# Attention phase of the graph layer: GpSimd's share of the value weighting moves to VectorE, with the matching semaphore counts

A Trainium2 kernel in raw Bass, reviewed for correctness before it was run.

## The reference

~~~python
import numpy as np
import jax
import jax.numpy as jnp
def _softmax(x, axis=-1):
    return jax.nn.softmax(x, axis=axis)
def _gelu(x):
    return jax.nn.gelu(x, approximate=True)
def _silu(x):
    return jax.nn.silu(x)
def _sigmoid(x):
    return jax.nn.sigmoid(x)
def _layernorm(x, axis=-1, eps=1e-05):
    m = jnp.mean(x, axis=axis, keepdims=True)
    v = jnp.var(x, axis=axis, keepdims=True)
    return (x - m) / jnp.sqrt(v + eps)
def _scatter_add(tgt, idx, src, axis=0):
    return tgt.at[idx].add(src)
def _segment_sum(src, seg, n):
    return jax.ops.segment_sum(src, seg, n)
kernel_name = 'mk_gnn_resnorm_d1_gnn_r8_f27491'
def setup_inputs(seed: int=0):
    np.random.seed(seed)
    _w = jnp.asarray
    def _rec_inputs():
        import jax
        import jax.numpy as jnp
        _gk = jax.random.key(seed)
        x = -0.0003019 + 1 * jax.random.normal(jax.random.fold_in(_gk, 1), (6250, 512), jnp.float32)
        _s = jax.random.randint(jax.random.fold_in(_gk, 2), (50000,), 0, 6250, jnp.int32)
        _d = jax.random.randint(jax.random.fold_in(_gk, 3), (50000,), 0, 6250, jnp.int32)
        _loop = jnp.arange(6250, dtype=jnp.int32)
        src = jnp.concatenate([_s, _d, _loop])
        dst = jnp.concatenate([_d, _s, _loop])
        _o = jnp.argsort(dst, stable=True)
        src = src[_o]
        dst = dst[_o]
        return (x, src, dst)
    x, src, dst = _rec_inputs()
    def _L0_gnn_setup():
        import jax, jax.numpy as jnp
        import numpy as np
        N_NODES = 5000
        N_EDGES = 80000
        DIM_H = 512
        N_HEADS = 8
        D_HEAD = DIM_H // N_HEADS
        def _exphormer_attn(x, edge_index, Wq, Wk, Wv):
            N, D = x.shape
            H, d = (N_HEADS, D_HEAD)
            Q = (x @ Wq).reshape(N, H, d)
            K = (x @ Wk).reshape(N, H, d)
            V = (x @ Wv).reshape(N, H, d)
            src, dst = (edge_index[0], edge_index[1])
            scale = np.float32(1.0 / np.sqrt(d))
            score = jnp.einsum('ehd,ehd->eh', K[src], Q[dst]) * scale
            score = jnp.exp(jnp.clip(score, -5.0, 5.0))[..., None]
            msg = V[src] * score
            wV = jax.ops.segment_sum(msg, dst, num_segments=N)
            Z = jax.ops.segment_sum(score, dst, num_segments=N)
            return (wV / (Z + 1e-06)).reshape(N, D)
        key = jax.random.key(seed)
        ks = jax.random.split(key, 8)
        x = jax.random.normal(ks[0], (N_NODES, DIM_H), dtype=jnp.float32)
        edge_index = jax.random.randint(ks[1], (2, N_EDGES), 0, N_NODES, dtype=jnp.int32)
        virt_h = jax.random.normal(ks[2], (1, DIM_H), dtype=jnp.float32)
        virt_edge_index = jnp.zeros((2, 1), dtype=jnp.int32)
        s = 1.0 / np.sqrt(DIM_H)
        Wq = jax.random.normal(ks[3], (DIM_H, DIM_H), dtype=jnp.float32) * s
        Wk = jax.random.normal(ks[4], (DIM_H, DIM_H), dtype=jnp.float32) * s
        Wv = jax.random.normal(ks[5], (DIM_H, DIM_H), dtype=jnp.float32) * s
        bn_gamma = jnp.ones((DIM_H,), dtype=jnp.float32)
        bn_beta = jnp.zeros((DIM_H,), dtype=jnp.float32)
        return {'x': x, 'edge_index': edge_index, 'virt_h': virt_h, 'virt_edge_index': virt_edge_index, 'Wq': Wq, 'Wk': Wk, 'Wv': Wv, 'bn_gamma': bn_gamma, 'bn_beta': bn_beta}
    _L0_gnn_all = _L0_gnn_setup()
    _L0_gnn_in = {k: v for k, v in _L0_gnn_all.items() if k in ('virt_h', 'virt_edge_index', 'Wq', 'Wk', 'Wv', 'bn_gamma', 'bn_beta')}
    del _L0_gnn_all
    return {'x': x, 'src': src, 'dst': dst, 'L0_gnn_virt_h': _L0_gnn_in['virt_h'], 'L0_gnn_virt_edge_index': _L0_gnn_in['virt_edge_index'], 'L0_gnn_Wq': _L0_gnn_in['Wq'], 'L0_gnn_Wk': _L0_gnn_in['Wk'], 'L0_gnn_Wv': _L0_gnn_in['Wv'], 'L0_gnn_bn_gamma': _L0_gnn_in['bn_gamma'], 'L0_gnn_bn_beta': _L0_gnn_in['bn_beta']}
def reference(x, src, dst, L0_gnn_virt_h, L0_gnn_virt_edge_index, L0_gnn_Wq, L0_gnn_Wk, L0_gnn_Wv, L0_gnn_bn_gamma, L0_gnn_bn_beta):
    import jax
    import jax.numpy as jnp
    def _L0_gnn_ref(x, edge_index, virt_h, virt_edge_index, Wq, Wk, Wv, bn_gamma, bn_beta):
        import jax, jax.numpy as jnp
        import numpy as np
        N_NODES = 5000
        N_EDGES = 80000
        DIM_H = 512
        N_HEADS = 8
        D_HEAD = DIM_H // N_HEADS
        def _exphormer_attn(x, edge_index, Wq, Wk, Wv):
            N, D = x.shape
            H, d = (N_HEADS, D_HEAD)
            Q = (x @ Wq).reshape(N, H, d)
            K = (x @ Wk).reshape(N, H, d)
            V = (x @ Wv).reshape(N, H, d)
            src, dst = (edge_index[0], edge_index[1])
            scale = np.float32(1.0 / np.sqrt(d))
            score = jnp.einsum('ehd,ehd->eh', K[src], Q[dst]) * scale
            score = jnp.exp(jnp.clip(score, -5.0, 5.0))[..., None]
            msg = V[src] * score
            wV = jax.ops.segment_sum(msg, dst, num_segments=N)
            Z = jax.ops.segment_sum(score, dst, num_segments=N)
            return (wV / (Z + 1e-06)).reshape(N, D)
        h_attn = _exphormer_attn(x, edge_index, Wq, Wk, Wv)
        h = x + h_attn
        mean = jnp.mean(h, axis=0)
        var = jnp.mean(jnp.square(h - mean), axis=0)
        return (h - mean) * jax.lax.rsqrt(var + 1e-05) * bn_gamma + bn_beta
    edge_index = jnp.stack([src, dst])
    x = _layernorm(x + _L0_gnn_ref(x, edge_index, L0_gnn_virt_h, L0_gnn_virt_edge_index, L0_gnn_Wq, L0_gnn_Wk, L0_gnn_Wv, L0_gnn_bn_gamma, L0_gnn_bn_beta), axis=-1)
    return x
_drawn_inputs = setup_inputs
def setup_inputs(seed=0):
    import zlib
    import numpy as np
    out = dict(_drawn_inputs(seed))
    spreads = {'L0_gnn_bn_gamma': (1.0, 0.2), 'L0_gnn_bn_beta': (0.0, 0.1)}
    factors = {}
    for name, (base, spread) in spreads.items():
        noise = np.random.default_rng([zlib.crc32(name.encode()), seed]).standard_normal(out[name].shape)
        drawn = base * np.exp(spread * noise) if base else spread * noise
        out[name] = jnp.asarray(drawn.astype(out[name].dtype))
    for name, factor in factors.items():
        out[name] = (out[name] * factor).astype(out[name].dtype)
    return out
~~~

## The kernel before

This version passed the check below.

Parts that the change does not touch are left out, as marked.

~~~python
from contextlib import ExitStack
import concourse.bass as bass
from concourse import mybir
F32 = mybir.dt.float32
BF16 = mybir.dt.bfloat16
I32 = mybir.dt.int32
F32R = mybir.dt.float32r
U32 = mybir.dt.uint32
ALU = mybir.AluOpType
ACT = mybir.ActivationFunctionType
AX = mybir.AxisListType
P = 128
N_NODES, DIM, HEADS = 6250, 512, 8
D_HEAD = DIM // HEADS
N_EDGES = 106250
TILES = -(-N_NODES // P)
ROWS = TILES * P
BLOCKS = -(-N_EDGES // P)
BLOCKS_IN = BLOCKS + 1
STAIRS = BLOCKS + TILES - 1
PAIRS = -(-STAIRS // 2)
VISITS = 2 * PAIRS
VTILES = -(-(VISITS + 1) // P)
VCOLS = VTILES * P
RING = 8
ROUNDS = PAIRS // RING
IDX_PAIRS = 2
DIGITS_AT = 36
LB_PAIRS = 2
CHUNKS = DIM // P
SKIP = 65536.0
KEEP, X_RING, FIRST_X = 36, 4, 4
LOADS = 8
SQ_RING = 7
X_SLOTS = 6
FIVE, POOL_PLACES, ACT_SCALES = 5, 35, (39, 41, 43, 45, 47)
RZ_EARLY, SCALED_EARLY, ADDED_EARLY = 40, 5, 3
XB_RING, XB_AHEAD = 4, 2
ACT_HEADS = 4
POOL_HEADS = 1
PE_HEAD, ACT_HEAD, DVE_HEAD, POOL_HEAD = 104, 152, 208, 84
BITS = 7
AGG = DIM + HEADS
KVW = 2 * DIM + HEADS
HALF = AGG // 2
X_EARLY = FIRST_X + 4 * X_SLOTS
VBODY = 2 * RING
LCOLS = VCOLS + P
MASKS = -(-(VISITS + VBODY - 2) // VBODY)
LAST_ROWS = N_NODES - (TILES - 1) * P
def wait(eng, sem, value):
    if not (isinstance(value, int) and value <= 0):
        eng.wait_ge(sem, value)
def wait_apart(eng, sem, value):
# ... lines 55 to 58 left out
def first_pass(p):
    return KEEP + p // 4 if p % 4 == 3 or p == TILES - 1 else p - p // 4
def pool_adds(p):
    return p % FIVE in (1, 3) and p < POOL_PLACES
def x_in_kv(kv, t, n=1):
    slot, first = (t - FIRST_X) // 4, (t - FIRST_X) % 4
    return kv[:, slot, :, :].rearrange("p a n -> p (a n)")[:, first * DIM:(first + n) * DIM]
def project(nc, block, xT, x, wq, wk, wv, beta, edges, dlast, xb_d, kv_d, q_d, t_d, cnt_d, lb_d, nb_d, tabs, kv, first, soft):
    src_t, bits_row, cnt_row, ident = tabs
    lb, nb, q_tile, zeros, less, eps = first
    DUOS = TILES // 2
    LAST = DUOS - 1
    LONE = TILES - 1
    SIDE = 3 * DIM // 2
    KLEFT = SIDE - DIM
    DEEP = CHUNKS // 2
    X_DUOS = 3
    with ExitStack() as ctx:
        def sb(name, shape, dt):
            return ctx.enter_context(nc.sbuf_tensor(name, shape, dt))
        def sem(name):
            return ctx.enter_context(nc.semaphore(name))
# ... lines 81 to 88 left out
        places = ctx.enter_context(nc.psum_tensor("places", [P, 4, 2 * DIM], F32))
        def spare(row, width, dt=F32, parts=P):
            flat = kv[0:parts, :, :, :].rearrange("p s a n -> p (s a n)")[:, row * KVW:row * KVW + width]
            return flat if dt is F32 else flat.bitcast(dt)
        dl, k128, ends = spare(0, BLOCKS_IN, I32), spare(1, BLOCKS_IN, I32), spare(2, BLOCKS_IN)
        below = spare(3, VCOLS)
# ... lines 95 to 133 left out
        TABLE_DUO = 12
# ... lines 135 to 261 left out
        def _(pe):
            def product(out, left, right, fresh=True, told=True):
                for c in range(DEEP):
                    for cols in (slice(0, DIM), slice(DIM, SIDE)):
                        last = pe.matmul(out[:, cols], left[:, c, :], right[:, c, cols], start=fresh and c == 0,
                                         stop=c == DEEP - 1, skip_group_check=True)
                if told:
                    last.then_inc(s_prod, 1)
            def by_sum(g, n, k):
                pe.wait_ge(s_sums, 4 * g + k)
                wait(pe, s_wt, k if g == 0 else 0)
                product(place(g, n), s_sb[:, g % 2, k - 1, :, :], t_sb[:, k - 1, :, :])
            pe.wait_ge(s_x[X_DUOS - 1], 16)
# ... lines 275 to 280 left out
            for g in range(LAST):
# ... lines 282 to 312 left out
                pe.wait_ge(s_kc, g + 2)
                wait(pe, s_wt, 4 if g == 0 else 0)
                product(place(g, 4), a_part(g, 1, 1), t_sb[:, 3, :, :])
                pe.wait_ge(s_u, 3 * g + 1)
# ... lines 317 to 338 left out
        def _(act):
            def digits_after(n):
                return [BITS - 1 - (n - 21)] if 21 <= n < 21 + BITS else []
            def sign(b):
                act.wait_ge(s_digit, BITS - b)
# ... lines 344 to 368 left out
        def _(dve):
# ... lines 370 to 386 left out
            def x_sums(g):
                dve.wait_ge(s_x[g % X_DUOS], duo_x(g))
                if g > 1:
                    dve.wait_ge(s_prod, made(g - 2, 7))
                s1, s2, s3, s4 = (s_sb[:, g % 2, n, :, :] for n in range(4))
                dve.tensor_tensor(s1, a_part(g, 1, 0), a_part(g, 1, 1), ALU.add).then_inc(s_sums, 1)
                dve.wait_ge(s_sums, 4 * g + 1)
                dve.tensor_tensor(s2, s1, a_part(g, 0, 0), ALU.subtract).then_inc(s_sums, 1)
                dve.tensor_tensor(s3, a_part(g, 0, 0), a_part(g, 1, 0), ALU.subtract).then_inc(s_sums, 1)
                dve.wait_ge(s_sums, 4 * g + 2)
                dve.tensor_tensor(s4, a_part(g, 0, 1), s2, ALU.subtract).then_inc(s_sums, 1)
            def split(q, scores, n, done, stored):
                wait(dve, done, stored)
# ... lines 400 to 488 left out
                if g == TABLE_DUO:
                    dve.wait_ge(s_tr, 1)
                    dve.tensor_copy(src_t[:, :], place(g, 1)[:, 0:VCOLS]).then_inc(s_trc, 1)
                dve.wait_ge(s_prod, made(g, 2))
                dve.wait_ge(s_p1, g + 1)
                dve.tensor_tensor(u2[:, :], place(g, 1)[:, 0:SIDE], p1[:, :], ALU.add).then_inc(s_u, 1)
                tables(3 * g)
                dve.wait_ge(s_prod, made(g, 3))
                split(q_a, place(g, 0)[:, 0:DIM], 2 * g + 1, s_qa, 16 * g)
                dve.wait_ge(s_prod, made(g, 4))
                dve.wait_ge(s_u, 3 * g + 1)
                dve.tensor_tensor(u3[:, :], place(g, 2)[:, 0:SIDE], u2[:, :], ALU.add).then_inc(s_u, 1)
                if g + 1 < LAST:
                    x_sums(g + 1)
                tables(3 * g + 1)
                dve.wait_ge(s_prod, made(g, 5))
                dve.tensor_tensor(u4[:, :], place(g, 3)[:, 0:SIDE], u2[:, :], ALU.add).then_inc(s_u, 1)
                wait(dve, s_kvb, 16 * g)
                dve.wait_ge(s_u, 3 * g + 2)
                dve.tensor_tensor(kv_b[:, KLEFT:2 * DIM], place(g, 3)[:, 0:SIDE], u3[:, :],
                                  ALU.add).then_inc(s_c22, 1)
                tables(3 * g + 2)
                dve.wait_ge(s_prod, made(g, 6))
                dve.tensor_tensor(c21[:, :], u3[:, 0:DIM], place(g, 4)[:, 0:DIM], ALU.subtract).then_inc(s_c21, 1)
                dve.tensor_tensor(kv_b[:, 0:KLEFT], u3[:, DIM:SIDE], place(g, 4)[:, DIM:SIDE],
                                  ALU.subtract).then_inc(s_c21, 1)
                dve.wait_ge(s_c21, 2 * g + 1)
                split(q_b, c21[:, :], 2 * g + 2, s_qb, 16 * g)
                dve.wait_ge(s_prod, made(g, 7))
                dve.wait_ge(s_kva, 16 * (g + 1))
                dve.wait_ge(s_u, 3 * g + 3)
                dve.tensor_tensor(kv_a[:, KLEFT:2 * DIM], place(g, 5)[:, 0:SIDE], u4[:, :],
                                  ALU.add).then_inc(s_c12, 1)
            dve.wait_ge(s_prod, made(LAST, 4))
            split(q_a, place(LAST, 2)[:, 0:DIM], 2 * LAST + 1, s_qa, 16 * LAST)
            dve.wait_ge(s_prod, made(LAST, 5))
            split(q_b, place(LAST, 2)[:, DIM:2 * DIM], 2 * LAST + 2, s_qb, 16 * LAST)
            dve.wait_ge(s_prod, made(LAST, 6))
            split(q_c, place(LAST, 3)[:, 0:DIM], 2 * LAST + 3, s_qa, 0)
def attend(nc, block, kv_d, q_d, lb_d, nb_d, xb_d, tabs, agg, rz, kv, first, x_first, s_first, s_slots, soft):
    lb, nb, q_tile, zeros, less, eps = first
    src_t, bits_row, cnt_row, ident = tabs
    with ExitStack() as ctx:
        def sb(name, shape, dt):
            return ctx.enter_context(nc.sbuf_tensor(name, shape, dt))
        def ps(name, shape, dt):
            return ctx.enter_context(nc.psum_tensor(name, shape, dt))
        def sem(name):
            return ctx.enter_context(nc.semaphore(name))
        def sems(name):
            return [sem(f"{name}{s}") for s in range(RING)]
        idx = sb("idx", [P, RING, 2], I32)
        mm_sb = sb("mm_sb", [P, RING // 2, 2, 4 * P], F32R)
        raw = sb("raw", [P, RING, 2, HEADS], F32)
        idle = sb("idle", [P, 1], F32)
        acc = ps("acc", [P, 2, 2 * DIM], F32)
        mm_ps = ps("mm_ps", [P, 2, 4 * P], F32)
        q_ps = ps("q_ps", [P, 2, DIM], F32)
        s_g = [soft[f"s_g{s}"] for s in range(RING)]
        s_mul, s_red, s_clip, s_exp = sems("s_mul"), sems("s_red"), sems("s_clip"), sems("s_exp")
        s_v, s_seg = sems("s_v"), [soft[f"s_seg{s}"] for s in range(RING)]
        s_mm = [sem(f"s_mm{n}") for n in range(RING // 2)]
        s_t_first, s_w = sem("s_t_first"), sem("s_w")
        s_lb = [soft[f"s_lb{g}"] for g in range(RING // LB_PAIRS)]
        s_idx = [sem(f"s_idx{g}") for g in range(RING // IDX_PAIRS)]
        s_nb, s_q = soft["s_nb"], soft["s_q"]
        s_qx, s_evc, s_evict = (soft[n] for n in ("s_qx", "s_evc", "s_evict"))
        s_rz = soft["s_rz_early"]
        POOL_LAG, GATHER_LAG = 5, 6
        LOOKAHEAD, LAG = 4, 3
        def pipeline(eng, step, head):
            for q in range(-LOOKAHEAD, RING):
                step(q, q % RING, 1 + q // RING)
            with nc.Fori(1, ROUNDS - 1, engines=[eng.engine], head_slot={eng.engine: head}) as i:
                for s in range(RING):
                    step(i * RING + s, s, i + 1)
            for q in range((ROUNDS - 1) * RING, PAIRS + LAG):
                step(q, q % RING, q // RING + 1)
        def there(q):
            return not isinstance(q, int) or 0 <= q < PAIRS
        def unsignalled(q):
            return not isinstance(q, int) or q < PAIRS - RING
        def at(s, fills, ahead):
            return (s + ahead) % RING, fills + (s + ahead) // RING
        def follow(eng, tiles):
            now, before = eng.alloc_register("mask_now"), eng.alloc_register("mask_before")
            regs = [eng.alloc_register(f"tile_{n}") for n in range(tiles)]
            for r in (now, *regs):
                eng.reg_mov(r, 0)
            def fetch(mask):
                eng.reg_mov(before, now)
                if not isinstance(mask, int) or mask < MASKS:
                    eng.reg_load(now, bits_row[0:1, bass.ds(mask, 1)])
            def bit(k, earlier=False):
                mask = eng.snap(before if earlier else now, min_val=0, max_val=2 ** VBODY - 1)
                return (mask >> k) & 1
            fetch(0)
            return regs, fetch, bit
        def one_hot(s, u, by_node):
            n = 2 * (s % 2) + u
            return mm_sb[:, s // 2, by_node, n * P:(n + 1) * P]
        def heads(ap):
            return ap.rearrange("p a (h d) -> p a h d", d=D_HEAD)
        def weigh(eng, s, first, n):
            v = heads(kv[:, s, :, DIM:2 * DIM])[:, :, first:first + n, :]
            w = kv[:, s, :, 2 * DIM + first:2 * DIM + first + n].unsqueeze(3).broadcast_to([P, 2, n, D_HEAD])
            return eng.tensor_tensor(v, v, w, ALU.mult)
        @block.sync
        def _(sp):
            def load(t):
                sp.dma_start(q_tile[:, bass.ds(t % 2, 1), :].rearrange("p a n -> p (a n)"),
                             q_d[bass.ds(t * P, P), :]).then_inc(s_q, 16)
            sp.wait_ge(soft["s_tb"], 48)
            sp.wait_ge(soft["s_qa"], 16 * (TILES // 2 + 1))
            sp.wait_ge(soft["s_qb"], 16 * (TILES // 2))
            with sp.Fori(2, TILES) as t:
                used = sp.value_load(cnt_row[0:1, bass.ds(t - 2, 1)], min_val=1, max_val=VISITS)
                wait_apart(sp, s_qx, (used + 1) >> 1)
                sp.wait_ge(s_q, 16 * t)
                load(t)
            for t in range(FIRST_X):
                sp.dma_start(x_first[:, t, :], xb_d[t * P:(t + 1) * P, :]).then_inc(s_first, 16)
            for s in range(X_SLOTS):
                t = FIRST_X + 4 * s
                sp.wait_ge(s_seg[s], 1)
                sp.dma_start(x_in_kv(kv, t, 4).rearrange("p (t n) -> p t n", n=DIM),
                             xb_d[t * P:(t + 4) * P, :].rearrange("(t p) n -> p t n", p=P)).then_inc(s_slots, 16)
        @block.gpsimd
        def _(pool):
            def index(q, s, fills):
                last = s + IDX_PAIRS - 1
                wait_apart(pool, s_g[last], 32 * (fills - 1))
                pool.tensor_copy(idx[:, s:last + 1, :].rearrange("p a n -> p (a n)"),
                                 src_t[:, bass.ds(2 * q, 2 * IDX_PAIRS)]).then_inc(s_idx[s // IDX_PAIRS], 1)
            def gather(q, s, fills, u):
                if u == 0:
                    if s % IDX_PAIRS == 0:
                        wait_apart(pool, s_idx[s // IDX_PAIRS], fills)
                pool.indirect_dma_start(kv[:, s, u, 0:2 * DIM], None, kv_d,
                                        bass.IndirectOffsetOnAxis(idx[:, s, u:u + 1], 0),
                                        bounds_check=N_NODES - 1, oob_is_err=False
                                        ).then_inc(s_g[s], 16)
            def step(q, s, fills):
                p = q - POOL_LAG
                sp, fp = at(s, fills, -POOL_LAG)
                if there(q):
                    wait_apart(pool, s_w, q + 1 - GATHER_LAG)
                if there(q):
                    gather(q, s, fills, 0)
                if there(q + 2) and s % IDX_PAIRS == IDX_PAIRS - 2:
                    index(q + 2, *at(s, fills, 2))
                if there(q):
                    gather(q, s, fills, 1)
                if s % 2 and there(p):
                    wait_apart(pool, s_exp[sp], fp)
                    weigh(pool, sp, HEADS - POOL_HEADS, POOL_HEADS).then_inc(s_v[sp], 1)
            pool.wait_ge(soft["s_trc"], 1)
            index(0, 0, 1)
            pool.wait_ge(soft["s_kva"], 16 * (TILES // 2 + 1))
            pool.wait_ge(soft["s_kvb"], 16 * (TILES // 2 + 1))
            for s in range(RING):
                step(s, s, 1)
            with nc.Fori(1, ROUNDS, engines=[pool.engine], head_slot={pool.engine: POOL_HEAD}) as i:
                for s in range(RING):
                    step(i * RING + s, s, i + 1)
            for q in range(ROUNDS * RING, PAIRS + POOL_LAG):
                step(q, q % RING, q // RING + 1)
        @block.vector
        def _(dve):
            def ready(value):
                return value if isinstance(value, int) else dve.snap(dve.to_reg(value))
            def step(q, s, fills):
                (s1, f1), (s2, f2) = at(s, fills, -1), at(s, fills, -2)
                gathered, rows_of_q = ready(32 * fills), ready(q + 1)
                if there(q):
                    dve.wait_ge(s_g[s], gathered)
                    dve.wait_ge(s_qx, rows_of_q)
                    k = kv[:, s, :, 0:DIM]
                    dve.tensor_tensor(k, q_ps[:, :, :], k,
                                      ALU.mult).then_inc(s_mul[s], 1)
                if there(q - 1):
                    dve.wait_ge(s_red[s1], f1)
                    dve.tensor_scalar(raw[:, s1, :, :], raw[:, s1, :, :], -5.0, 5.0, ALU.max,
                                      ALU.min).then_inc(s_clip[s1], 1)
                if there(q - 2):
                    dve.wait_ge(s_exp[s2], f2)
                    weigh(dve, s2, ACT_HEADS, HEADS - ACT_HEADS - (POOL_HEADS if s % 2 == 0 else 0)).then_inc(s_w, 1)
                if there(q):
                    dve.wait_ge(s_mul[s], fills)
                    dve.tensor_reduce(raw[:, s, :, :], heads(kv[:, s, :, 0:DIM]), AX.X,
                                      ALU.add).then_inc(s_red[s], 1)
            pipeline(dve, step, DVE_HEAD)
            early = slice(0, RZ_EARLY)
            dve.wait_ge(s_evc, RZ_EARLY)
            dve.tensor_scalar(rz[:, early, :], agg[:, early, DIM:AGG], 1e-6, None, ALU.add).then_inc(s_rz, 1)
            dve.wait_ge(s_rz, 1)
            dve.reciprocal(rz[:, early, :], rz[:, early, :]).then_inc(s_rz, 1)
            dve.wait_ge(s_rz, 2)
            for t in [first_pass(p) for p in range(TILES) if not pool_adds(p)][:SCALED_EARLY]:
                r = rz[:, t, :].unsqueeze(2).broadcast_to([P, HEADS, D_HEAD])
                v = agg[:, t, 0:DIM].rearrange("p (h d) -> p h d", d=D_HEAD)
                dve.tensor_tensor(v, v, r, ALU.mult).then_inc(s_rz, 1)
        @block.scalar
        def _(act):
            act.wait_ge(soft["s_visit"], 4)
            act.wait_ge(soft["s_xb"], TILES)
            for n in range(XB_RING):
                act.wait_ge(soft[f"s_xbst{n}"], 16 * len(range(n, TILES, XB_RING)))
            act.memzero(idle[:, :]).then_inc(s_evict, 2)
            def bits_of(q, s):
                act.dma_start(lb[0:BITS + 1, s:s + LB_PAIRS, :].rearrange("b a n -> b (a n)"),
                              lb_d[:, bass.ds(q * 2 * P, LB_PAIRS * 2 * P)]).then_inc(s_lb[s // LB_PAIRS], 16)
            (tile_reg,), fetch, bit = follow(act, 1)
            def evict(t):
                par = t % 2
                both = acc[:, bass.ds(par, 1), DIM - HALF:DIM + HALF]
                act.copy(agg[:, bass.ds(t, 1), :], both).then_inc(s_evc, 1)
                wait_apart(act, s_evc, t + 1)
                act.mul(both.bitcast(U32), both.bitcast(U32), 0.0).then_inc(s_evict, 1)
            def weighed(s, u, h):
                v = kv[:, s, u, DIM + h * D_HEAD:DIM + (h + 1) * D_HEAD]
                return act.activation(v, v, ACT.Copy, scale=kv[:, s, u, 2 * DIM + h:2 * DIM + h + 1])
            def step(q, s, fills):
                e, a = q - LAG, q + 3
                se, fe = at(s, fills, -LAG)
                sa, fa = at(s, fills, 3)
                if s % 2 and there(a):
                    if isinstance(a, int) and a == 0:
                        act.wait_ge(s_t_first, 1)
                    else:
                        act.wait_ge(s_qx, q + 2)
                    act.activation(mm_sb[:, sa // 2, :, :], mm_ps[:, :, :], ACT.Relu,
                                   bias=less[:, 0:1]).then_inc(s_mm[sa // 2], 1)
                if there(q):
                    act.wait_ge(s_clip[s], fills)
                    act.activation(kv[:, s, :, 2 * DIM:KVW], raw[:, s, :, :], ACT.Exp).then_inc(s_exp[s], 1)
                    act.wait_ge(s_exp[s], fills)
                    for u in range(2):
                        for h in range(ACT_HEADS):
                            last = weighed(s, u, h)
                    last.then_inc(s_v[s], 1)
                if not isinstance(q, int) or q >= 0 and there(q + RING):
                    if s % LB_PAIRS == 0:
                        bits_of(q + RING, s)
                if there(e):
                    t0 = act.snap(tile_reg, min_val=0, max_val=TILES - 1)
                    over = act.snap(sum(bit((2 * (s - LAG) + n + VBODY - 2) % VBODY,
                                            earlier=2 * (s - LAG) + n + VBODY - 2 < VBODY) for n in (1, 2)),
                                    min_val=0, max_val=2)
                    with act.If(over > 0):
                        if unsignalled(e):
                            act.wait_ge(s_qx, q + 2)
                        else:
                            act.wait_ge(s_seg[se], 1)
                        evict(t0)
                        with act.If(over > 1):
                            evict((t0 + 1).with_bounds(min_val=1, max_val=TILES - 1))
                    act.reg_mov(tile_reg, t0 + over)
                if s == RING - 1:
                    fetch(q // RING + 2 if isinstance(q, int) else fills + 1)
            pipeline(act, step, ACT_HEAD)
        @block.tensor
        def _(pe):
            PLACES = RING
            pe.wait_ge(soft["s_visit"], 4)
            tile_regs, fetch, bit = follow(pe, PLACES)
            pe.wait_ge(soft["s_kc"], TILES // 2 + 3)
            def clear():
                pe.wait_ge(soft["s_split"], 2 * TILES)
                pe.wait_ge(soft["s_mem"], 1)
                for par in range(2):
                    for n in range(DIM - HALF, DIM + HALF, HALF // 2):
                        pe.matmul(acc[:, par, n:n + HALF // 2], zeros[:, 0:P], zeros[:, :], start=True,
                                  stop=True)
            pe.wait_ge(s_nb, 16)
            def step(q, s, fills):
                a, b, c = q + 4, q + 1, q - 2
                (sa, fa), (sb_, fb), (sc, fc) = at(s, fills, 4), at(s, fills, 1), at(s, fills, -2)
                if there(b):
                    tiles = []
                    for u in range(2):
                        v = 2 * sb_ + u
                        tile = pe.snap(pe.snap(tile_regs[(v - 1) % PLACES], min_val=0, max_val=TILES - 1)
                                       + bit(2 * s + u), min_val=0, max_val=TILES - 1)
                        pe.reg_mov(tile_regs[v % PLACES], tile)
                        tiles.append(tile)
                    multiplied = fills if isinstance(fills, int) else pe.to_reg(fills)
                    pe.wait_ge(s_mm[sb_ // 2], fb)
                    pe.wait_ge(s_q, 16 * (tiles[1] + 1))
                    for u in range(2):
                        for n in range(2):
                            part_q = q_tile[:, bass.ds(tiles[u] % 2, 1), n * DIM:(n + 1) * DIM].bitcast(F32R)
                            last = pe.matmul(q_ps[:, u, :], one_hot(sb_, u, 1), part_q, start=(n == 0),
                                             stop=(n == 1))
                            if u == n == 0 and there(q):
                                last._wait_ge(s_mul[s], multiplied)
                    last.then_inc(s_qx, 1)
                if isinstance(q, int) and q == 0:
                    clear()
                if there(c):
                    tiles = [pe.snap(tile_regs[(2 * sc + u) % PLACES], min_val=0, max_val=TILES - 1)
                             for u in range(2)]
                    pe.wait_ge(s_v[sc], (1 if sc % 2 else 2) * fc)
                    pe.wait_ge(s_w, c + 1)
                    pe.wait_ge(s_evict, tiles[1] + 1)
                    for u in range(2):
                        par = tiles[u] % 2
                        m = one_hot(sc, u, 0).bitcast(F32)
                        for n in range(2):
                            last = pe.matmul(acc[:, bass.ds(par, 1), DIM - (1 - n) * HALF:DIM + n * HALF], m,
                                             kv[:, sc, u, DIM + n * HALF:DIM + (n + 1) * HALF],
                                             start=False, stop=True, skip_group_check=True)
                    if not unsignalled(c):
                        last.then_inc(s_seg[sc], 1)
                if s % 2 == 0 and there(a):
                    pe.wait_ge(s_lb[sa // LB_PAIRS], 16 * fa)
                    m1, f1 = at(s, fills, 2)
                    wait(pe, s_mm[m1 // 2], f1)
                    for n in range(4):
                        pe.matmul(mm_ps[:, 0, n * P:(n + 1) * P], lb[:, sa + n // 2, n % 2 * P:(n % 2 + 1) * P],
                                  nb[:, :], start=True, stop=True)
                    last = pe.matmul(mm_ps[:, 1, :], nb[:, :], lb[:, sa:sa + 2, :], start=True, stop=True)
                    if isinstance(a, int) and a == 0:
                        last.then_inc(s_t_first, 1)
                if s == RING - 1:
                    fetch(q // RING + 2 if isinstance(q, int) else fills + 1)
            pipeline(pe, step, PE_HEAD)
def normalise(nc, block, xb_d, gamma, out, ident, agg, rz, kv, first, x_first, s_first, s_slots, soft):
    with ExitStack() as ctx:
        def sb(name, shape, dt):
            return ctx.enter_context(nc.sbuf_tensor(name, shape, dt))
        def sem(name):
            return ctx.enter_context(nc.semaphore(name))
        lb, _, q_tile, _, _, eps = first
        x_sb = q_tile[:, :, :].rearrange("p a (b n) -> p (a b) n", n=DIM)
        rest = lb[:, :, :].rearrange("p a n -> p (a n)").bitcast(F32)
        gam, amp = rest[:, 0:DIM], rest[:, DIM:2 * DIM]
        ones, ones_last = sb("ones", [P, P], F32), sb("ones_last", [P, P], F32)
        sq = sb("sq", [P, SQ_RING, DIM], F32)
        stats = sb("stats", [P, TILES, 6], F32)
        mv = sb("mv", [P, TILES, 2], F32)
        std, shift = sb("std", [P, TILES], F32), sb("shift", [P, TILES], F32)
        banks = ctx.enter_context(nc.psum_tensor("banks", [P, 8, DIM], F32))
        SCALED, Y_BANKS = 4, 7
        rz_ps, mean_ps, var_ps = banks[:, 5, 0:TILES * HEADS], banks[:, 6, :], banks[:, 7, :]
        amp_ps = var_ps
        s_ld = [sem(f"s_ld{n}") for n in range(LOADS)]
        s_gam, s_one, s_rz, s_scale, s_ascale, s_hd, s_hp, s_pre, s_sum = (
            sem("s_gam"), sem("s_one"), sem("s_rz"), sem("s_scale"), sem("s_ascale"), sem("s_hd"), sem("s_hp"),
            sem("s_pre"), sem("s_sum"))
        s_d, s_sq, s_sqp, s_var, s_amp = sem("s_d"), sem("s_sq"), sem("s_sqp"), sem("s_var"), sem("s_amp")
        s_y, s_yx, s_pa, s_pv, s_st, s_mv, s_std = (sem("s_y"), sem("s_yx"), sem("s_pa"), sem("s_pv"), sem("s_st"),
                                                    sem("s_mv"), sem("s_std"))
        s_rs, s_sh, s_o, s_out = sem("s_rs"), sem("s_sh"), sem("s_o"), sem("s_out")
        ENDS = (3, *range(8, TILES - 5, FIVE), TILES - 2, TILES)
        GROUPS = len(ENDS)
        again = range(KEEP, TILES - X_RING)
        def row(t):
            return agg[:, t, 0:DIM]
        def by_head(ap):
            return ap.rearrange("p (h d) -> p h d", d=D_HEAD)
        def x_tile(t, last=False):
            n = t if t < KEEP else t - KEEP if last and t in again else KEEP + (t - KEEP) % X_RING
            if n < FIRST_X:
                return x_first[:, n, :]
            return x_in_kv(kv, n) if n < KEEP else x_sb[:, n - KEEP, :]
        def loaded(t, last=False):
            if t < FIRST_X:
                return s_first, 16 * FIRST_X
            if t < X_EARLY:
                return s_slots, 16 * X_SLOTS
            in_order = [first_pass(p) for p in range(TILES) if first_pass(p) >= X_EARLY]
            n = len(in_order) + t - KEEP if last and t in again else in_order.index(t)
            return s_ld[n % LOADS], 16 * (n // LOADS + 1)
        def act_bank(k):
            return banks[:, 4 if k % 2 else 7, :]
        def group(g):
            return slice(ENDS[g - 1] if g else 0, ENDS[g])
        def group_of(t):
            return sum(t >= end for end in ENDS)
        def added(p):
            return (s_hp if pool_adds(p) else s_hd), sum(pool_adds(n) == pool_adds(p) for n in range(p + 1))
        pres = [p for p in range(POOL_PLACES - POOL_PLACES % FIVE)
                if p % FIVE == 3 or p % FIVE == 2 and p // FIVE % 2]
        AFTER = 7
        def in_pre(p):
# ... lines 875 to 888 left out
        def line(t):
            return banks[:, bank(t), :] if on_pe(t) else row(t)
        def weights(t):
            return ones_last if t == TILES - 1 else ones
        @block.sync
        def _(sp):
# ... lines 895 to 913 left out
        def _(pool):
            pool.wait_ge(soft[f"s_seg{(PAIRS - 1) % RING}"], 1)
            pool.memset(ones[:, :], 1.0 / N_NODES)
            pool.memset(ones_last[:, :], 1.0 / N_NODES).then_inc(s_one, 1)
# ... lines 918 to 991 left out
        def _(act):
            act.wait_ge(soft["s_rz_early"], 2)
            for p in range(TILES):
                t = first_pass(p)
                if not pool_adds(p) and p not in ACT_SCALES:
                    continue
                if t >= RZ_EARLY:
                    act.wait_ge(s_rz, 2)
                scaled = row(t)
                if p in ACT_SCALES:
                    k = ACT_SCALES.index(p)
                    scaled = act_bank(k)
                    if k > 1:
                        act.wait_ge(*added(ACT_SCALES[k - 2]))
                    else:
                        act.wait_ge(soft["s_evict"], TILES + 2)
                for h in range(HEADS):
                    head = slice(h * D_HEAD, (h + 1) * D_HEAD)
                    last = act.activation(scaled[:, head], agg[:, t, head], ACT.Copy, scale=rz[:, t, h:h + 1])
# ... lines 1011 to 1034 left out
        def _(dve):
# ... lines 1036 to 1053 left out
            def scale(n):
                t = first_pass(to_scale[n])
                r = rz_ps[:, t * HEADS:(t + 1) * HEADS]
                dve.tensor_tensor(by_head(banks[:, n % SCALED, :]), by_head(row(t)),
                                  r.unsqueeze(2).broadcast_to([P, HEADS, D_HEAD]), ALU.mult).then_inc(s_scale, 1)
            dve.wait_ge(soft["s_rz_early"], 2 + SCALED_EARLY)
            for p in ready[ADDED_EARLY:]:
# ... lines 1061 to 1085 left out
            def moments(t):
                if on_pe(t):
                    dve.wait_ge(s_yx, lines_on_pe(t))
                else:
                    dve.wait_ge(s_pv, t + 1 - lines_on_pe(t))
                dve.bn_stats(stats[:, t, :], line(t)).then_inc(s_st, 1)
# ... lines 1092 to 1101 left out
            for t in range(TILES + 6):
                g = ENDS.index(t - 5) if t - 5 in ENDS else None
                if t < TILES and on_pe(t):
                    times_amp(t)
                if t == 0:
# ... lines 1107 to 1115 left out
def program(nc, xT, x, wq, wk, wv, gamma, beta, edges, dlast, out):
    kv_d = nc.dram_tensor("kv_d", (ROWS, 2 * DIM), F32, kind="Internal").ap()
    q_d = nc.dram_tensor("q_d", (ROWS, 2 * DIM), F32, kind="Internal").ap()
    t_d = nc.dram_tensor("t_d", (VCOLS,), I32, kind="Internal").ap()
    xb_d = nc.dram_tensor("xb_d", (ROWS, DIM), F32, kind="Internal").ap()
    lb_d = nc.dram_tensor("lb_d", (BITS + 1, VCOLS * P), BF16, kind="Internal").ap()
    nb_d = nc.dram_tensor("nb_d", (BITS + 1, P), BF16, kind="Internal").ap()
    cnt_d = nc.dram_tensor("cnt_d", (64,), I32, kind="Internal").ap()
    with ExitStack() as ctx:
        def sb(name, shape, dt):
            return ctx.enter_context(nc.sbuf_tensor(name, shape, dt))
        soft = {name: ctx.enter_context(nc.semaphore(name)) for name in (
            "s_dl", "s_rows", "s_td", "s_tb", "s_lbd", "s_bet", *(f"s_xr{n}" for n in range(XB_RING)),
            *(f"s_xbst{n}" for n in range(XB_RING)), *(f"s_g{n}" for n in range(RING)))}
        soft.update((name, ctx.enter_context(nc.semaphore(name))) for name in (
# ... lines 1131 to 1145 left out
        agg = sb("agg", [P, TILES, AGG], F32)
        rz = sb("rz", [P, TILES, HEADS], F32)
        x_first = sb("x_first", [P, FIRST_X, DIM], F32)
        s_first, s_slots = (ctx.enter_context(nc.semaphore(name)) for name in ("s_first", "s_slots"))
        attend(nc, block, kv_d, q_d, lb_d, nb_d, xb_d, tabs, agg, rz, kv, first, x_first, s_first, s_slots, soft)
        normalise(nc, block, xb_d, gamma, out, tabs[-1], agg, rz, kv, first, x_first, s_first, s_slots, soft)
def kernel(**inputs):
# ... lines 1153 to 1175 left out
    for name, a in arrays.items():
        aps[name] = nc.dram_tensor(f"in_{name}", a.shape, mybir.dt.from_np(a.dtype), kind="ExternalInput").ap()
    out = nc.dram_tensor("out_rows", (ROWS, DIM), F32, kind="ExternalOutput").ap()
# ... lines 1179 to 1182 left out
~~~

## The change

GpSimd used to weight head 7 of every even-numbered pair, while VectorE did the other upper heads and ScalarE heads 0 to 3. The change leaves GpSimd with only the index copies and the row gathers. VectorE now weights heads 4 to 7 of every pair. TensorE therefore expects one `s_v` increment per fill on every slot, and GpSimd's lagged tail after the loop is dropped.

~~~diff
--- before.py
+++ after.py
@@ -553,9 +553,9 @@
         s_idx = [sem(f"s_idx{g}") for g in range(RING // IDX_PAIRS)]
         s_nb, s_q = soft["s_nb"], soft["s_q"]
         s_qx, s_evc, s_evict = (soft[n] for n in ("s_qx", "s_evc", "s_evict"))
         s_rz = soft["s_rz_early"]
-        POOL_LAG, GATHER_LAG = 5, 6
+        GATHER_LAG = 6
         LOOKAHEAD, LAG = 4, 3
         def pipeline(eng, step, head):
             for q in range(-LOOKAHEAD, RING):
                 step(q, q % RING, 1 + q // RING)
@@ -628,21 +628,16 @@
                                         bass.IndirectOffsetOnAxis(idx[:, s, u:u + 1], 0),
                                         bounds_check=N_NODES - 1, oob_is_err=False
                                         ).then_inc(s_g[s], 16)
             def step(q, s, fills):
-                p = q - POOL_LAG
-                sp, fp = at(s, fills, -POOL_LAG)
                 if there(q):
                     wait_apart(pool, s_w, q + 1 - GATHER_LAG)
                 if there(q):
                     gather(q, s, fills, 0)
                 if there(q + 2) and s % IDX_PAIRS == IDX_PAIRS - 2:
                     index(q + 2, *at(s, fills, 2))
                 if there(q):
                     gather(q, s, fills, 1)
-                if s % 2 and there(p):
-                    wait_apart(pool, s_exp[sp], fp)
-                    weigh(pool, sp, HEADS - POOL_HEADS, POOL_HEADS).then_inc(s_v[sp], 1)
             pool.wait_ge(soft["s_trc"], 1)
             index(0, 0, 1)
             pool.wait_ge(soft["s_kva"], 16 * (TILES // 2 + 1))
             pool.wait_ge(soft["s_kvb"], 16 * (TILES // 2 + 1))
@@ -650,9 +645,9 @@
                 step(s, s, 1)
             with nc.Fori(1, ROUNDS, engines=[pool.engine], head_slot={pool.engine: POOL_HEAD}) as i:
                 for s in range(RING):
                     step(i * RING + s, s, i + 1)
-            for q in range(ROUNDS * RING, PAIRS + POOL_LAG):
+            for q in range(ROUNDS * RING, PAIRS):
                 step(q, q % RING, q // RING + 1)
         @block.vector
         def _(dve):
             def ready(value):
@@ -671,9 +666,9 @@
                     dve.tensor_scalar(raw[:, s1, :, :], raw[:, s1, :, :], -5.0, 5.0, ALU.max,
                                       ALU.min).then_inc(s_clip[s1], 1)
                 if there(q - 2):
                     dve.wait_ge(s_exp[s2], f2)
-                    weigh(dve, s2, ACT_HEADS, HEADS - ACT_HEADS - (POOL_HEADS if s % 2 == 0 else 0)).then_inc(s_w, 1)
+                    weigh(dve, s2, ACT_HEADS, HEADS - ACT_HEADS).then_inc(s_w, 1)
                 if there(q):
                     dve.wait_ge(s_mul[s], fills)
                     dve.tensor_reduce(raw[:, s, :, :], heads(kv[:, s, :, 0:DIM]), AX.X,
                                       ALU.add).then_inc(s_red[s], 1)
@@ -787,9 +782,9 @@
                     clear()
                 if there(c):
                     tiles = [pe.snap(tile_regs[(2 * sc + u) % PLACES], min_val=0, max_val=TILES - 1)
                              for u in range(2)]
-                    pe.wait_ge(s_v[sc], (1 if sc % 2 else 2) * fc)
+                    pe.wait_ge(s_v[sc], fc)
                     pe.wait_ge(s_w, c + 1)
                     pe.wait_ge(s_evict, tiles[1] + 1)
                     for u in range(2):
                         par = tiles[u] % 2
~~~

## The check

The check is the build for the chip, then a run in the instruction-level simulator with its race detector on. The run must end, and the outputs must be finite and agree with the reference within bounds. The ways it can end:

A. it passes
B. a data race: two accesses to the same memory (SBUF, PSUM or DRAM) that nothing orders, a PSUM bank conflict among them
C. a semaphore race: a wait that different increments can meet, or an increment or clear that is not ordered with a wait and can change what the wait sees
D. deadlock or hang: instructions wait on each other for ever, whether the build finds the cycle, the simulator stops, or the run times out
E. NaN or inf turns up in an output or on the way
F. wrong values: finite, but they differ from the reference by more than the check allows
G. a read of memory that was never written or still holds another tile's data, or an access out of bounds
H. the build refuses the kernel: no space, an operand or instruction that the hardware rules do not allow, or a check of the builder such as low-precision accumulation
I. the chip stops the program with an error

## The review, before the run

**Sizes.** `BLOCKS` = 831, `TILES` = 49, `STAIRS` = 879, `PAIRS` = 440 and `ROUNDS` = 55. 440 is exactly 55 × 8, so the new `range(ROUNDS * RING, PAIRS)` is empty. GpSimd's unrolled steps 0–7 plus `Fori(1, ROUNDS)` gather pairs 0–439 once each.

**Head coverage.** ScalarE does heads 0–3 through `weighed`. VectorE now runs `weigh(dve, s2, ACT_HEADS, HEADS - ACT_HEADS)`, heads 4–7, on both parities. Odd slots already used that shape. No head is missed or scaled twice.

**`s_v` counts.** The old even slots received one increment from ScalarE and one from GpSimd, against a wait of `2 * fc`. Only `last.then_inc(s_v[s], 1)` remains, and the wait is `fc`. For s = 0 and 1, `at(s, fills, -2)` gives slots 6 and 7 with `fills - 1`, which is right. The next fill's increment cannot come early, because it needs a gather that follows the read.

**`s_w`.** VectorE still increments once per pair, and TensorE still waits for `c + 1`. Head 7 of even pairs is now covered by this wait.

**Gather over a live slot.** Gather q overwrites pair q−8. It waits for `s_w` ≥ q−5, so VectorE has weighted pair q−6 in its step q−4. That step first waited for `s_qx` ≥ q−3, which TensorE raises in its step q−5. TensorE had issued the accumulation of pair q−8 in step q−6. The V reads are finished, and VectorE's K reads are older still. None of this used the removed wait on `s_exp`.

**`idx` reuse.** `index(q + 2)` rewrites the entries of pairs q−6 and q−5. The first is covered by `s_w`, the second by the wait on `s_g[last]`. Each gather pair still waits for `s_idx`.

**Slot reuse at the end.** The x loads wait for `s_seg`. TensorE raises it after reading the slot, having waited for `s_v` and `s_w`. All remaining writers are therefore covered.

**Deadlock.** One consumer and one producer are removed together. The gather lag of six is unchanged, and no new cyclic wait appears.

**Build and numerics.** `POOL_LAG` has no remaining use in `attend`. The products are the same on another engine. GpSimd's shorter loop changes padding before `head_slot`; nothing shown makes that an error.

**Least trusted place.** Inside the loop `there(q + 2)` is always true because q is symbolic. At i = 54, s = 6, GpSimd therefore runs `index(440, 0, 56)`. It reads `src_t[:, 880:884]`, which is inside the 896 columns, and writes `idx[:, 0:2, :]`. Its wait is `s_g[1]` ≥ 1760, which 55 fills provide.

The 56th `s_idx[0]` increment is never waited for. Formerly later GpSimd `weigh` instructions raised `s_v`. With in-order completion they carried this write through TensorE and the last `s_seg` to GpSimd's normalise phase. Now no later compute instruction does.

`ones` is the first allocation of `normalise` and `idx` the first of `attend`, so they probably share an address. `pool.memset(ones[:, :], 1.0 / N_NODES)` then follows the stray copy on the same engine without a completion wait between them.

This is write after write, on the same partitions and so the same cores, in one FIFO. The Trainium skill's page "GPSIMD Engine Reference" warns about reading partitions that a different core wrote, which is not this case. The values are right. A detector that demands a semaphore even for same-engine overwrites would report it. The `wait_apart(act, s_evc, t + 1)` between ScalarE's read and its overwrite of `acc` hints that this may be so. TensorE's back-to-back accumulations pass without such waits, though they may be a special case. This is the one suspicion that the shown code does not fully close.

Chances: A 0.57, B 0.31, C 0.04, D 0.02, E 0.01, F 0.01, G 0.02, H 0.02, I 0.00.

Forecast: A

## The result

The version failed with a data race.

~~~text
RaceCondition: Single-core race (core 0)
WRITE(ones) without proper synchronization with prior op WRITE(idx) which is Pool instruction #1277, but this WRITE is only synchronized with Pool instructions through #1272.
Prior Instruction I-3133 :  PL TensorCopy out=[dt.int32@idx_set:[[16, 128], [1, 4]]] in=[dt.int32@src_t_set:R[Pool_tmp_3140][[896, 128], [1, 4]]]  update:S[s_idx0]++1
Current Instruction I-8477 :  PL Memset wait:S[s_seg7]>=1 out=[dt.float32@ones_set:[[128, 128], [1, 128]]] mode=Const constant=958907820 
~~~

## The repair

A later version passed the same check. Against the failing version:

~~~diff
--- before.py
+++ after.py
@@ -637,22 +637,22 @@
                     index(q + 2, *at(s, fills, 2))
                 if there(q):
                     gather(q, s, fills, 1)
             pool.wait_ge(soft["s_trc"], 1)
             index(0, 0, 1)
             pool.wait_ge(soft["s_kva"], 16 * (TILES // 2 + 1))
             pool.wait_ge(soft["s_kvb"], 16 * (TILES // 2 + 1))
             for s in range(RING):
                 step(s, s, 1)
-            with nc.Fori(1, ROUNDS, engines=[pool.engine], head_slot={pool.engine: POOL_HEAD}) as i:
+            with nc.Fori(1, ROUNDS - 1, engines=[pool.engine], head_slot={pool.engine: POOL_HEAD}) as i:
                 for s in range(RING):
                     step(i * RING + s, s, i + 1)
-            for q in range(ROUNDS * RING, PAIRS):
+            for q in range((ROUNDS - 1) * RING, PAIRS):
                 step(q, q % RING, q // RING + 1)
         @block.vector
         def _(dve):
             def ready(value):
                 return value if isinstance(value, int) else dve.snap(dve.to_reg(value))
             def step(q, s, fills):
                 (s1, f1), (s2, f2) = at(s, fills, -1), at(s, fills, -2)
                 gathered, rows_of_q = ready(32 * fills), ready(q + 1)
                 if there(q):
~~~

## Why

**The unconsumed copy.** GpSimd's main loop is `with nc.Fori(1, ROUNDS, engines=[pool.engine], head_slot={pool.engine: POOL_HEAD}) as i:`, so i runs from 1 to 54. Inside it q is symbolic, and `there` starts with `not isinstance(q, int)`. The guard `if there(q + 2) and s % IDX_PAIRS == IDX_PAIRS - 2:` is therefore true at every even s of every trip.

At i = 54, s = 6, q is 438. `index(q + 2, *at(s, fills, 2))` becomes `index(440, 0, 56)`, although `PAIRS` is 440 and no pair 440 exists.

The `s_idx[0]` increments are one from `index(0, 0, 1)`, one from unrolled step 6 and 54 from the loop, 56 in all. Gathers wait for 1 to 55. The last copy writes `idx` and nothing waits for it.

**The tool message.** The prior instruction updates `S[s_idx0]` and reads `src_t` at a register address, so it is the loop's copy at s = 6. Each earlier trip's copy is waited for by the next trip's gather on slot 0, which leaves the copy of i = 54.

Counting only copies and gathers, the preceding copy is `index(438, 6, 55)` at s = 4. Three gathers and the first gather of pair 438 follow it, and the stray copy comes fifth. That fits #1272 and #1277. On that count #1272 is covered because gather 438 waits for its `s_idx[3]`. `pool.memset(ones[:, :], 1.0 / N_NODES)` waits only on `s_seg7`, which brings nothing newer from Pool. `ones` shares bytes with `idx`, as the message shows.

**Why the version before passed.** The stray copy was already there. With `POOL_LAG` = 5, GpSimd ran later `weigh` instructions: pair 434 at q = 439, then 436 and 438 at q = 441 and 443. They raised `s_v`, TensorE waited for it, and its last `s_seg` came after. A later Pool completion covered the earlier copy. Deleting those `weigh` calls removed that cover. That the detector accepts a later Pool completion as cover is inferred from the pass before and the failure after.

**The repair.** The loop ends at `ROUNDS - 1`, and `range((ROUNDS - 1) * RING, PAIRS)` unrolls pairs 432 to 439 with integer q. At q = 438, `there(440)` is now false and the copy is never emitted. The last copy is `index(438, 6, 55)`, which gather 438 waits for. Slot 0's 55 increments meet waits 1 to 55.

Both changed lines are needed: the first takes the last round out of the loop, the second supplies it. This is a cure, since the unordered write itself is gone. The repair leaves the wider VectorE `weigh` and the `s_v` wait of `fc` as they were, so those two edits are not the fault.

**Not settled.** The exact rule by which Pool instructions are numbered is not shown. Nor is it shown whether a wait on `s_idx[0]` ≥ 56 before the memset would also pass (not run).

## On a chip

Probably only the checker objects: both writes cover the same partitions on one engine, and the Trainium skill's page "GPSIMD Engine Reference" says each core serves its own 16 partitions and starts the next instruction after finishing its share of the previous one. If the copy did land after the memset, part of `ones` would hold the raw bits of `src_t[:, 880:884]`, and the means could be wrong. No chip run is shown.

## The review in hindsight

The review found the cause almost exactly: `index(440, 0, 56)`, the 56th increment without a wait, the cover lost with GpSimd's `weigh`, and the likely overlap of `ones` with `idx`. It gave B 0.31 and still forecast A.

The sentence "This is write after write, on the same partitions and so the same cores, in one FIFO." is right as a description. What went wrong is the weight the forecast gave it: program order on one engine was taken as more likely than not to satisfy the detector, while the review admitted that the suspicion was not closed.

The code leaned the other way. VectorE waits on its own `s_mul` before `tensor_reduce`, and ScalarE on its own `s_exp` and on `s_evc` before overwriting `acc`. These are read-after-write and write-after-read pairs, so they do not prove the write-after-write rule, but they show that program order is not relied on in those places. TensorE's accumulations, offered as counter-evidence, all go through one matmul path and say little about GpSimd.

A second sign stood nearby. `pipeline` loops only to `ROUNDS - 1` and unrolls the last round, so that `there` can see the end; GpSimd's own loop did not.

## What to carry to other kernels

When work is removed from an engine, list its remaining instructions whose completion nothing waits for, because the removed ones may have carried their ordering to later phases. Look-ahead guards that are always true for a symbolic loop index can emit a prefetch past the end in the last trip; count increments against waits there, and consider unrolling that trip so that the guard sees an integer. Where memory is used again in a later phase, an overwrite by the same engine (here GpSimd) still needs an ordering path that this race detector recognises.
